# A change to a kernel

A Trainium2 kernel in raw Bass. Each change is traced through the code before it is run; then its result is given, and at the end why.

## The inputs

From the reference program:

~~~python
kernel_name = 'mk_macaron_d2_jaxref_r8_a78b52'
~~~

The reference program's inputs, by name, type and shape:

~~~text
L0_attn_x: float32 [16, 256, 128]
L0_attn_qkv_w: float32 [384, 128]
L0_attn_qkv_b: float32 [384]
L0_attn_out_w: float32 [128, 128]
L0_attn_out_b: float32 [128]
L0_ffn_wqkv: float32 [2, 128, 1536]
L0_ffn_q_scale: float32 [2, 64]
L0_ffn_k_scale: float32 [2, 64]
L0_ffn_wo: float32 [2, 512, 128]
L0_ffn_ln_g: float32 [2, 128]
L0_ffn_ln_b: float32 [2, 128]
L0_ffn_w1: float32 [2, 128, 682]
L0_ffn_b1: float32 [2, 682]
L0_ffn_w2: float32 [2, 341, 128]
L0_ffn_b2: float32 [2, 128]
L1_attn_qkv_weight: float32 [384, 128]
L1_attn_proj_weight: float32 [128, 128]
L1_attn_proj_bias: float32 [128]
L1_ffn_wr: float32 [128, 8]
L1_ffn_br: float32 [8]
L1_ffn_w1: float32 [8, 128, 512]
L1_ffn_b1: float32 [8, 512]
L1_ffn_w2: float32 [8, 512, 128]
L1_ffn_b2: float32 [8, 128]
~~~

## The kernel

This version passes the check below. Parts that the changes do not touch are left out, as marked.

~~~python
from contextlib import ExitStack
import numpy as np
import concourse.bass as bass
from concourse import mybir
F32 = mybir.dt.float32
F32R = mybir.dt.float32r
BF16 = mybir.dt.bfloat16
ALU = mybir.AluOpType
ACT = mybir.ActivationFunctionType
AX = mybir.AxisListType.X
SEQS, T, D = 16, 256, 128
LANES = 2
TURNS = SEQS // LANES
TILES = T // 128
P = 128
HEADS, DH, WIN = 8, 64, 64
INNER = HEADS * DH
HID = int(D * 4 * 2 / 3)
HC = 3
DEPTH = 2
QK_SCALE = 8.0
ST_HEADS = ((0, 2), (1, 3), (0, 2, 4, 6), (4, 6), (5, 7), (1, 3, 5, 7))
J0W, J1W = 192, 128
JW = J0W + J1W
AH, ADH = 16, 8
SLOT = 32
O_TILE = (AH - 1) * (ADH + 1) + P
ROW_POS, ROW_ONE, ROW_MHI, ROW_MLO = 24, 25, 26, 27
NE, EF = 8, 512
EC = EF // P
LH = 32
LDH = D // LH
EPS = 1e-5
MASKED = -1e30
LN_SET = "natural_log_exp_and_others"
LN_RATE = dict(x_in=1, mean_ready=1, centered=1, squared=1, var_ready=1, log_var=1, rstd=1, normed=1)
LAYER_RATE = dict(
# ... lines 38 to 42 left out
def ffn_rates():
    r = {k: v * DEPTH for k, v in LAYER_RATE.items()}
    for k, v in LN_RATE.items():
        r[k] = v * (1 + DEPTH)
    r["x_in"] = 1
    r["x_out"] = 1
    return r
ATTN_RATE = LN_RATE | dict(
# ... lines 51 to 53 left out
MOE_RATE = LN_RATE | dict(
    h_hi=1, h_lo=1, qk_ready=1, ss=1, ss_max=1, t_cos=1, t_sin=1, t_sum=1, qk_rot=1, qkT_ready=1, mT_sb=1,
    mT_ready=1, up_ready=NE, gelu_sb=NE, u_hi=NE, u_lo=NE, down_ready=NE, u_sb=NE + 1, oT_ready=1, x_out=1)
LIN_RATE = LN_RATE | dict(
    h_hi=1, h_lo=1, qk_ready=1, v_ready=1, qT_sb=1, v_sb=1, s_ready=1, m_hi=1, m_lo=1, o_ready=1,
    t_sum=1, o_rec=1, o_sb=1, oT_hi=1, oT_lo=1, proj_ready=1, x_out=1)
PHASES = [("ffn", ffn_rates()), ("attn", ATTN_RATE), ("ffn", ffn_rates()),
          ("moe", MOE_RATE), ("lin", LIN_RATE), ("moe", MOE_RATE)]
def shape_constants():
# ... lines 63 to 102 left out
    order = np.tile(np.arange(NE, 0, -1), (P, TILES))
# ... lines 104 to 112 left out
def build(nc, io, at):
    ctx = ExitStack()
    with ctx:
        def sb(name, shape, dt=F32, on=ctx):
            return on.enter_context(nc.sbuf_tensor(name, shape, dt))
        def sem(name):
            return ctx.enter_context(nc.semaphore(name))
        lanes = range(LANES)
        R = [ctx.enter_context(nc.psum_tensor(f"psum{L}", [P, 4, 512], F32)) for L in lanes]
        X = sb("x_all", [P, SEQS, T])
        Xl = [sb(f"x{L}", [P, T]) for L in lanes]
        Y = [sb(f"y{L}", [P, T + 1]) for L in lanes]
        cen = [sb(f"centered{L}", [P, T]) for L in lanes]
# ... lines 126 to 129 left out
        A = [w[:, 0:2048] for w in work]
        B = [w[:, 2048:4096] for w in work]
        C = [w[:, 4096:6144] for w in work]
# ... lines 133 to 136 left out
        PT = [w[:, 2048:2048 + HEADS * JW].rearrange("p (h i) -> p h i", h=HEADS) for w in work]
        q_par = [(w[:, 0:1024].rearrange("p (c t) -> p c t", c=4), w[:, 4608:5632].rearrange("p (c t) -> p c t", c=4))
                 for w in work]
        O = [w[:, 0:TILES * INNER] for w in work]
        U = [w[:, 2048:2048 + HC * T].rearrange("p (c t) -> p c t", c=HC) for w in work]
        G = [w[:, 2816:2816 + HC * T].rearrange("p (c t) -> p c t", c=HC) for w in work]
        ones = sb("mean_weights", [P, P])
        one_col = sb("one_col", [P, 2])
        eps = sb("eps", [P, 1])
# ... lines 146 to 172 left out
        AW = 4 * P * 2 + 2 * P
        LW = 4 * P
        FW = 3 * INNER + 4 * P + 2 * HC * P + HC * P
        aw_hi, aw_lo = sb("attn_w_hi", [P, AW], F32R), sb("attn_w_lo", [P, AW], F32R)
        N_STAGE = at["slope_eye"][1]
        with ExitStack() as early:
            stage = sb("stage", [P, N_STAGE], on=early)
            scl = sb("scales", [P, DEPTH, 2, 2, DH], on=early)
            raw_small = sb("raw_small", [P, AW], on=early)
        hh = [sb(f"h_hi{L}", [P, T], F32R) for L in lanes]
        hl = [sb(f"h_lo{L}", [P, T], F32R) for L in lanes]
        oh = [sb(f"o_hi{L}", [P, 4, T], F32R) for L in lanes]
        ol = [sb(f"o_lo{L}", [P, 4, T], F32R) for L in lanes]
        with ExitStack() as ffn_only:
# ... lines 187 to 190 left out
            V = [w[:, 0:TILES * HEADS * (DH + 1)].rearrange("p (t h d) -> p t h d", t=TILES, h=HEADS) for w in Vw]
# ... lines 192 to 200 left out
        raw_lin = work[0][:, NE * EF:NE * EF + LW]
        part = lambda name: stage[:, at[name][0]:at[name][1]]
        raw_e = [work[L][:, 0:NE * EF].rearrange("p (e f) -> p e f", e=NE) for L in lanes]
        S = {name: [sem(f"{name}{L}") for L in lanes] for name in sorted(set().union(*[r for _, r in PHASES]))}
# ... lines 205 to 208 left out
        xo_ready, xo_sb, stored = sem("xo_ready"), sem("xo_sb"), sem("stored")
        def counter(ph, turn):
            base = {n: sum(r.get(n, 0) for _, r in PHASES[:ph]) * TURNS for n in S}
            base["x_out"] += 1
            rate = PHASES[ph][1]
            def value(name, k=1):
                return turn * rate[name] + (base[name] + k)
            return value
        def st_task(L, k):
            hs = ST_HEADS[k]
            lo, hi, w = (J0W, JW, J1W) if len(hs) == 4 else (0, J0W, J0W)
            return (PT[L][:, hs[0]:hs[-1] + 1:2, lo:hi],
                    R[L][:, k % 4, 0:len(hs) * w].rearrange("p (h i) -> p h i", h=len(hs)))
        def APT(L, t):
            return C[L][:, (t % 4) * 512:(t % 4 + 1) * 512]
        def AV(L):
            return Vw[L][:, 0:TILES * AH * (ADH + 1)]\
                .rearrange("p (t h d) -> p t h d", t=TILES, h=AH)
        def EG(L):
            return A[L][:, 0:EC * T].rearrange("p (c t) -> p c t", c=EC)
        def ffn_turns(engine, ph, slot):
            def body(turn, follows):
                v = counter(ph, turn)
                nxt = lambda name, k=1: v(name, k + PHASES[ph][1][name])
                slot((1, 0, v, turn), (0, 0, v, turn))
                slot((0, 1, v, turn), (1, 0, v, turn))
                slot((1, 1, v, turn), (0, 1, v, turn))
                slot((0, 0, nxt, turn + 1) if follows else None, (1, 1, v, turn))
            slot((0, 0, counter(ph, 0), 0), None)
            with engine.Fori(0, TURNS - 1) as turn:
                body(turn, True)
            body(TURNS - 1, False)
        block_ = ctx.enter_context(nc.Block())
        N_C = 8 + 12
        N_SMALL = 26
        @block_.sync
        def _(sp):
            x_t = io["x"].rearrange("b (n p) d -> p (b n) d", p=P)
# ... lines 247 to 261 left out
            for L in lanes:
                v = counter(3, 0)
                sp.wait_ge(S["x_out"][L], v("x_out", 0))
            sp.dma_start(raw_e[0], io["ew1"].rearrange("e h f -> h e f")).then_inc(ew_loaded, 16)
            sp.dma_start(raw_e[1].rearrange("p e (c n) -> p e c n", c=EC),
# ... lines 267 to 275 left out
            def load(dst, src):
                nonlocal n
                n += 1
                eng.dma_start(dst, src, allow_slow_non_contiguous=True).then_inc(small_loaded, 16)
# ... lines 280 to 300 left out
        def const(name):
            return io["consts"][:, at[name][0]:at[name][1]]
        @block_.gpsimd
        def _(pool):
# ... lines 305 to 308 left out
            load_small(pool)
            pool.memset(ones[:, :], 1.0 / D).then_inc(ready, 1)
            pool.memset(one_col[:, :], 1.0).then_inc(ready, 1)
            pool.memset(eps[:, :], EPS).then_inc(ready, 1)
            pool.memset(half_ln[:, :], float(8.0 * np.log(2.0))).then_inc(ready, 1)
            for L in lanes:
                pool.memset(Y[L][:, :], 0.0).then_inc(S["x_out"][L], 1)
                pool.memset(Vw[L][:, :], 1.0).then_inc(ready, 1)
            def ffn(ph):
                with pool.Fori(0, TURNS) as turn:
                    v = counter(ph, turn)
                    for l in range(DEPTH):
                        for L in lanes:
                            a = A[L].rearrange("p (g h d) -> p g h d", g=4, h=HEADS)
                            b = B[L].rearrange("p (g h d) -> p g h d", g=4, h=HEADS)
                            t = tab[:, l, 1, :, :, :].rearrange("p a b d -> p (a b) d")
                            pool.wait_ge(S["qk_sb"][L], v("qk_sb", l + 1))
                            for g in range(4):
                                for s in range(2):
                                    o_, i_ = slice(32 * s, 32 * s + 32), slice(32 - 32 * s, 64 - 32 * s)
                                    last = pool.tensor_tensor(
                                        b[:, g, :, o_], a[:, g, :, i_],
                                        t[:, g, o_].unsqueeze(1).to_broadcast([P, HEADS, 32]), ALU.mult)
                            last.then_inc(S["t_sin"][L], 1)
# ... lines 333 to 335 left out
        def _(act):
            def ln_stages(v, k, L, src_free=None):
                act.wait_ge(S["centered"][L], v("centered", k))
                act.activation(sqr[L][:, :], cen[L][:, :], ACT.Square).then_inc(S["squared"][L], 1)
            def ln_rstd(v, k, L, bank=3):
                act.wait_ge(S["var_ready"][L], v("var_ready", k))
                act.activation(lnv[L][:, :], R[L][:, bank, T:2 * T], ACT.Ln, bias=eps[:, 0:1])\
                    .then_inc(S["log_var"][L], 1)
                act.wait_ge(S["log_var"][L], v("log_var", k))
                act.activation(rst[L][:, :], lnv[L][:, :], ACT.Exp, scale=-0.5).then_inc(S["rstd"][L], 1)
            def layer_norm(v, k):
                for L in lanes:
                    ln_stages(v, k, L)
                for L in lanes:
                    ln_rstd(v, k, L)
            def ffn_slot(first, second):
                if first:
                    L, l, v, turn = first
                    if l == 0:
                        ln_stages(v, 1, L)
                if second:
                    exps(second, range(3, 4))
                if first:
                    if l == 0:
                        ln_rstd(v, 1, L)
                    act.wait_ge(S["qk_ready"][L], v("qk_ready", l + 1))
                    act.activation(A[L], R[L][:, :, :].rearrange("p b n -> p (b n)"), ACT.Copy)\
                        .then_inc(S["qk_sb"][L], 1)
                    act.wait_ge(S["qk_sb"][L], v("qk_sb", l + 1))
                    act.activation(sqs[:, :], A[L], ACT.Square).then_inc(S["sq_sb"][L], 1)
                if second:
                    exps(second, range(4, 6))
                if first:
                    act.wait_ge(S["v_ready"][L], v("v_ready", l + 1))
                    act.activation(V[L][:, :, :, 0:DH],
                                   R[L][:, 0:2, :].rearrange("p t (h d) -> p t h d", h=HEADS), ACT.Copy)\
                        .then_inc(S["v_sb"][L], 1)
                    act.wait_ge(S["ss_max"][L], v("ss_max", l + 1))
                    act.activation(sm[L][:, 64:96], sm[L][:, 32:64], ACT.Ln, scale=65536.0)\
                        .then_inc(S["ln_ss"][L], 1)
                    act.wait_ge(S["ln_ss"][L], v("ln_ss", l + 1))
                    act.activation(sm[L][:, 96:128], sm[L][:, 64:96], ACT.Exp, scale=-0.5,
                                   bias=half_ln[:, 0:1]).then_inc(S["rnorm"][L], 1)
                    act.wait_ge(S["qkT_ready"][L], v("qkT_ready", l + 1))
                    for g in range(2):
                        last = act.activation(q_par[L][g].rearrange("p c t -> p (c t)"),
                                              R[L][:, 2:4, :].rearrange("p b n -> p (b n)"), ACT.Copy,
                                              scale=parity[:, g:g + 1])
                    last.then_inc(S["qT_sb"][L], 1)
                if second:
                    M, m, w, _ = second
                    act.wait_ge(S["oT_ready"][M], w("oT_ready", m + 1))
                    act.activation(oh[M][:, :, :].rearrange("p c t -> p (c t)"),
                                   R[M][:, 0:2, :].rearrange("p b n -> p (b n)"), ACT.Copy)\
                        .then_inc(S["oT_hi"][M], 1)
                    ln_stages(w, 2 + m, M)
                    ln_rstd(w, 2 + m, M)
                if first:
                    exps(first, range(0, 2))
                if second:
                    act.wait_ge(S["up_ready"][M], w("up_ready", m + 1))
                    for c in range(HC):
                        last = act.activation(G[M][:, c, :], R[M][:, 2 + c // 2, (c % 2) * T:(c % 2 + 1) * T],
                                              ACT.Gelu, bias=b1[:, m, HC + c:HC + c + 1])
                    last.then_inc(S["gelu_sb"][M], 1)
                    act.preload_act_table_set(LN_SET)
                if first:
                    exps(first, range(2, 3))
            def exps(second, banks):
                M, m, w, _ = second
                for k in banks:
                    act.wait_ge(S["st_ready"][M], w("st_ready", 6 * m + k + 1))
                    dst, src = st_task(M, k)
                    act.activation(dst, src, ACT.Exp).then_inc(S["p_sb"][M], 1)
            def ffn(ph):
                act.preload_act_table_set(LN_SET)
                ffn_turns(act, ph, ffn_slot)
            def attn(ph):
                with act.Fori(0, TURNS) as turn:
                    v = counter(ph, turn)
                    layer_norm(v, 1)
                    for L in lanes:
                        for g, src in ((0, A), (1, B)):
                            act.wait_ge(S["t_cos"][L], v("t_cos", g + 1))
                            act.activation(ol[L][:, :, :].rearrange("p c t -> p (c t)") if g == 0 else
                                           oh[L][:, :, :].rearrange("p c t -> p (c t)"),
                                           src[L][:, 0:1024], ACT.Copy).then_inc(S["qT_sb"][L], 1)
                    for t in range(AH):
                        for L in lanes:
                            act.wait_ge(S["st_ready"][L], v("st_ready", t + 1))
                            if t >= 4:
                                act.wait_ge(S["o_ready"][L], v("o_ready", t - 3))
                            act.activation(APT(L, t), R[L][:, t % 3, :], ACT.Exp).then_inc(S["p_sb"][L], 1)
                    for L in lanes:
                        act.wait_ge(S["oT_ready"][L], v("oT_ready", 1))
                        act.activation(hh[L][:, :], R[L][:, 0, 0:T], ACT.Copy).then_inc(S["oT_hi"][L], 1)
            def moe(ph):
                with act.Fori(0, TURNS) as turn:
                    v = counter(ph, turn)
                    act.preload_act_table_set(LN_SET)
                    layer_norm(v, 1)
# ... lines 437 to 445 left out
            def lin(ph):
                with act.Fori(0, TURNS) as turn:
                    v = counter(ph, turn)
                    act.preload_act_table_set(LN_SET)
                    layer_norm(v, 1)
                    for L in lanes:
                        act.wait_ge(S["qk_ready"][L], v("qk_ready", 1))
                        act.activation(A[L][:, 0:T], R[L][:, 0, 0:T], ACT.Relu).then_inc(S["qT_sb"][L], 1)
                        act.wait_ge(S["v_ready"][L], v("v_ready", 1))
                        act.activation(A[L][:, T:3 * T], R[L][:, 1, :], ACT.Relu).then_inc(S["v_sb"][L], 1)
            def load(dst, src):
                act.dma_start(dst, src, allow_slow_non_contiguous=True).then_inc(c_loaded, 16)
            load(eye[:, :], const("eye"))
            load(stage[:, :], io["consts"][:, 0:N_STAGE])
            load(Tk[:, :, :].rearrange("p c t -> p (c t)"), const("kc"))
            load(lo_q[:, :], const("lo_q"))
# ... lines 462 to 480 left out
        def _(dve):
            steps = [0]
            def link(ins):
                steps[0] += 1
                ins.then_inc(chain, 1)
                dve.wait_ge(chain, steps[0])
            def split(hi, lo, src):
                link(dve.tensor_copy(hi, src))
                return dve.tensor_tensor(lo, src, hi.bitcast(F32), ALU.subtract)
            dve.wait_ge(c_loaded, 16 * N_C)
            link(dve.tensor_copy(eyeb[:, :], eye[:, :]))
# ... lines 492 to 509 left out
            link(split(aw_hi[:, :], aw_lo[:, :], raw_small[:, :]))
            link(dve.tensor_scalar(bq[:, :], bq[:, :], float(ADH) ** -0.5, None, ALU.mult))
            for c in range(4):
                link(dve.tensor_scalar(Tq[:, c, :], part("qc"), bq[:, c:c + 1], None, ALU.add))
                link(dve.tensor_scalar(Tk[:, c, :], Tk[:, c, :], bk[:, c:c + 1], None, ALU.add))
            dve.wait_ge(w_loaded, 16 * 7 * DEPTH)
            for l in range(DEPTH):
# ... lines 517 to 519 left out
                w1r = raw_rest[l][:, o2 - o1:o3 - o1]
                link(dve.tensor_scalar(w1r, w1r, lng[:, l:l + 1], None, ALU.mult))
                last = split(fw_hi[:, l, o1:FW], fw_lo[:, l, o1:FW], raw_rest[l])
                if l < DEPTH - 1:
# ... lines 524 to 526 left out
            dve.wait_ge(ready, 6)
            def x_in(v, turn):
                for L in lanes:
                    dve.wait_ge(S["x_out"][L], v("x_out", 0))
                    dve.tensor_copy(Xl[L][:, :], X[:, turn * LANES + L, :]).then_inc(S["x_in"][L], 1)
            def center(v, k, L, src):
                dve.wait_ge(S["mean_ready"][L], v("mean_ready", k))
                dve.tensor_tensor(cen[L][:, :], src, R[L][:, 3, 0:T], ALU.subtract).then_inc(S["centered"][L], 1)
            def halves(L):
                return ((slice(0, 64), slice(0, T)), (slice(64, P), slice(1, T + 1)))
            def normed_split(v, k, kh, L):
                dve.wait_ge(S["rstd"][L], v("rstd", k))
                dve.tensor_tensor(cen[L][:, :], cen[L][:, :], rst[L][:, :], ALU.mult).then_inc(S["normed"][L], 1)
                dve.wait_ge(S["normed"][L], v("normed", k))
                dve.tensor_copy(hh[L][:, :], cen[L][:, :]).then_inc(S["h_hi"][L], 1)
                dve.wait_ge(S["h_hi"][L], v("h_hi", kh))
                dve.tensor_tensor(hl[L][:, :], cen[L][:, :], hh[L][:, :].bitcast(F32), ALU.subtract)\
                    .then_inc(S["h_lo"][L], 1)
            def ffn_slot(first, second):
                if first:
                    L, l, v, turn = first
                    if l == 0:
                        dve.wait_ge(S["x_out"][L], v("x_out", 0))
                        dve.tensor_copy(Xl[L][:, :], X[:, turn * LANES + L, :]).then_inc(S["x_in"][L], 1)
                        dve.wait_ge(S["x_in"][L], v("x_in"))
                        center(v, 1, L, Xl[L][:, :])
                        dve.wait_ge(S["rstd"][L], v("rstd", 1))
                        for r, c in halves(L):
                            last = dve.tensor_tensor(Y[L][r, c], cen[L][r, :], rst[L][r, :], ALU.mult)
                        last.then_inc(S["normed"][L], 1)
                        dve.wait_ge(S["normed"][L], v("normed", 1))
                    else:
                        dve.wait_ge(S["resid2"][L], v("resid2", l))
                    dve.tensor_copy(hh[L][:, :], Y[L][:, 0:T]).then_inc(S["h_hi"][L], 1)
                    dve.wait_ge(S["h_hi"][L], v("h_hi", 2 * l + 1))
                    dve.tensor_tensor(hl[L][:, :], Y[L][:, 0:T], hh[L][:, :].bitcast(F32), ALU.subtract)\
                        .then_inc(S["h_lo"][L], 1)
                    a = A[L].rearrange("p (g h d) -> p g h d", g=4, h=HEADS)
                    c_ = C[L].rearrange("p (g h d) -> p g h d", g=4, h=HEADS)
# ... lines 566 to 572 left out
                    dve.wait_ge(S["ss"][L], v("ss", l + 1))
                    dve.tensor_scalar(sm[L][:, 32:64], sm[L][:, 0:32], 1e-24, None, ALU.max)\
                        .then_inc(S["ss_max"][L], 1)
                    dve.wait_ge(S["t_sin"][L], v("t_sin", l + 1))
# ... lines 577 to 602 left out
                if second:
                    dve.wait_ge(S["oT_hi"][M], w("oT_hi", m + 1))
                    dve.tensor_tensor(ol[M][:, :, :].rearrange("p c t -> p (c t)"),
                                      R[M][:, 0:2, :].rearrange("p b n -> p (b n)"),
                                      oh[M][:, :, :].rearrange("p c t -> p (c t)").bitcast(F32),
                                      ALU.subtract).then_inc(S["oT_lo"][M], 1)
                if first:
                    row_maxima(first, 0)
                if second:
                    dve.wait_ge(S["proj_ready"][M], w("proj_ready", m + 1))
                    for r, c in halves(M):
                        last = dve.tensor_tensor(Y[M][r, c], Y[M][r, c], R[M][r, 2, 0:T], ALU.add)
                    last.then_inc(S["resid"][M], 1)
                if first:
                    row_maxima(first, 1)
                if second:
                    dve.wait_ge(S["resid"][M], w("resid", m + 1))
                    center(w, 2 + m, M, Y[M][:, 0:T])
                if first:
                    row_maxima(first, 2)
                    dve.wait_ge(S["s_max"][L], v("s_max", 3 * l + 3))
                    mx = sm[L][:, 128:144].rearrange("p (t h) -> p t h", t=TILES)
                    dve.tensor_copy(mneg[L][:, :, 0:HEADS], mx).then_inc(S["m_hi"][L], 1)
                    dve.wait_ge(S["m_hi"][L], v("m_hi", l + 1))
                    dve.tensor_tensor(mneg[L][:, :, HEADS:2 * HEADS], mx, mneg[L][:, :, 0:HEADS],
                                      ALU.subtract).then_inc(S["m_lo"][L], 1)
                if first:
                    dve.wait_ge(S["mT_ready"][L], v("mT_ready", l + 1))
                    dve.tensor_copy(mT[L][0:2 * HEADS, :], R[L][0:2 * HEADS, 2, 0:T]).then_inc(S["mT_sb"][L], 1)
                if second:
                    normed_split(w, 2 + m, 2 * m + 2, M)
                    dve.wait_ge(S["gelu_sb"][M], w("gelu_sb", m + 1))
                    for c in range(HC):
                        last = dve.scalar_tensor_tensor(
                            out=U[M][:, c, :], in0=R[M][:, c // 2, (c % 2) * T:(c % 2 + 1) * T],
                            scalar=b1[:, m, c:c + 1], in1=G[M][:, c, :], op0=ALU.add, op1=ALU.mult)
                    last.then_inc(S["u_sb"][M], 1)
                    dve.wait_ge(S["u_sb"][M], w("u_sb", m + 1))
                    dve.tensor_copy(oh[M][:, 0:HC, :], U[M][:, :, :]).then_inc(S["u_hi"][M], 1)
                    dve.wait_ge(S["u_hi"][M], w("u_hi", m + 1))
                    dve.tensor_tensor(ol[M][:, 0:HC, :], U[M][:, :, :], oh[M][:, 0:HC, :].bitcast(F32),
                                      ALU.subtract).then_inc(S["u_lo"][M], 1)
                    dve.wait_ge(S["down_ready"][M], w("down_ready", m + 1))
                    for r, c in halves(M):
                        last = dve.scalar_tensor_tensor(
                            out=Y[M][r, c], in0=R[M][r, 0, 0:T], scalar=b2[r, m:m + 1], in1=Y[M][r, c],
                            op0=ALU.add, op1=ALU.add)
                    last.then_inc(S["resid2"][M], 1)
                    if m == DEPTH - 1:
                        dve.wait_ge(S["resid2"][M], w("resid2", DEPTH))
                        for r, c in halves(M):
                            last = dve.scalar_tensor_tensor(
                                out=X[r, turn * LANES + M, :], in0=Y[M][r, c], scalar=0.5, in1=Xl[M][r, :],
                                op0=ALU.mult, op1=ALU.add)
                        last.then_inc(S["x_out"][M], 1)
            def row_maxima(first, g):
                L, l, v, _ = first
                dve.wait_ge(S["s_ready"][L], v("s_ready", 3 * l + g + 1))
                if g == 0:
                    dst, src = sm[L][:, 128:136], R[L][:, 0:2, :].rearrange("p b (h j) -> p b h j", h=4)
                    dst = dst.rearrange("p (h b) -> p b h", b=2)
                else:
                    b_ = 2 if g == 1 else 0
                    dst = sm[L][:, 132 + 4 * g:136 + 4 * g].rearrange("p (h b) -> p b h", b=2)
                    src = R[L][:, b_:b_ + 2, 0:2 * J0W].rearrange("p b (h j) -> p b h j", h=2)
                dve.tensor_reduce(dst, src, AX, ALU.max, negate=True).then_inc(S["s_max"][L], 1)
            def ffn(ph):
                ffn_turns(dve, ph, ffn_slot)
            def ln_front(ph, v, turn):
                x_in(v, turn)
                for L in lanes:
                    dve.wait_ge(S["x_in"][L], v("x_in"))
                    center(v, 1, L, Xl[L][:, :])
                for L in lanes:
                    normed_split(v, 1, 1, L)
            def attn(ph):
                with dve.Fori(0, TURNS) as turn:
                    v = counter(ph, turn)
                    ln_front(ph, v, turn)
                    for L in lanes:
# ... lines 683 to 706 left out
                    for L in lanes:
# ... lines 708 to 711 left out
                        dve.tensor_tensor(mpad[L][:, :, :, ROW_MLO], mx, mpad[L][:, :, :, ROW_MHI],
                                          ALU.subtract).then_inc(S["m_lo"][L], 1)
                    for L in lanes:
                        dve.wait_ge(S["mT_ready"][L], v("mT_ready"))
# ... lines 716 to 732 left out
                    for L in lanes:
                        dve.wait_ge(S["oT_hi"][L], v("oT_hi"))
                        dve.tensor_tensor(hl[L][:, :], R[L][:, 0, 0:T], hh[L][:, :].bitcast(F32), ALU.subtract)\
                            .then_inc(S["oT_lo"][L], 1)
                    for L in lanes:
                        dve.wait_ge(S["proj_ready"][L], v("proj_ready"))
                        dve.scalar_tensor_tensor(out=X[:, turn * LANES + L, :], in0=R[L][:, 1, 0:T], scalar=ab[:, 0:1],
                                                 in1=Xl[L][:, :], op0=ALU.add, op1=ALU.add).then_inc(S["x_out"][L], 1)
            def moe(ph):
                with dve.Fori(0, TURNS) as turn:
                    v = counter(ph, turn)
                    ln_front(ph, v, turn)
                    for L in lanes:
# ... lines 746 to 766 left out
                    for e in range(NE):
                        for L in lanes:
# ... lines 769 to 772 left out
                            dve.wait_ge(S["u_hi"][L], v("u_hi", e + 1))
                            dve.tensor_tensor(ol[L][:, :, :], EG(L), oh[L][:, :, :].bitcast(F32), ALU.subtract)\
                                .then_inc(S["u_lo"][L], 1)
                        for L in lanes:
# ... lines 777 to 785 left out
                    for L in lanes:
                        dve.wait_ge(S["oT_ready"][L], v("oT_ready"))
                        dve.scalar_tensor_tensor(out=X[:, turn * LANES + L, :], in0=R[L][:, 3, 0:T], scalar=0.5,
                                                 in1=Xl[L][:, :], op0=ALU.mult, op1=ALU.add)\
                            .then_inc(S["x_out"][L], 1)
            def lin(ph):
                with dve.Fori(0, TURNS) as turn:
                    v = counter(ph, turn)
                    ln_front(ph, v, turn)
                    for L in lanes:
                        dve.wait_ge(S["s_ready"][L], v("s_ready"))
                        dve.tensor_tensor(B[L][:, 0:P], R[L][:, 2, 0:P], block[:, :], ALU.mult).then_inc(S["m_hi"][L], 1)
                        dve.tensor_scalar(B[L][:, P:2 * P], block[:, :], R[L][:, 2, P:P + 1], None, ALU.mult)\
                            .then_inc(S["m_lo"][L], 1)
                    for L in lanes:
                        dve.wait_ge(S["o_ready"][L], v("o_ready"))
                        dve.tensor_scalar(B[L][:, T:2 * T], R[L][:, 3, T:2 * T], 1e-15, None, ALU.add)\
                            .then_inc(S["t_sum"][L], 1)
                        dve.wait_ge(S["t_sum"][L], v("t_sum"))
# ... lines 805 to 811 left out
                        dve.tensor_tensor(ol[L][:, 0, :], B[L][:, 3 * T:4 * T], oh[L][:, 0, :].bitcast(F32),
                                          ALU.subtract).then_inc(S["oT_lo"][L], 1)
                    for L in lanes:
                        dve.wait_ge(S["proj_ready"][L], v("proj_ready"))
                        dve.scalar_tensor_tensor(out=X[:, turn * LANES + L, :], in0=R[L][:, 0, 0:T], scalar=lb_[:, 0:1],
                                                 in1=Xl[L][:, :], op0=ALU.add, op1=ALU.add).then_inc(S["x_out"][L], 1)
            ffn(0)
            for L in lanes:
# ... lines 820 to 837 left out
        def _(pe):
            def three(out, w_hi, w_lo, x_hi, x_lo, first, last):
                pe.matmul(out, w_hi, x_hi, start=first, stop=False)
                pe.matmul(out, w_lo, x_hi, start=False, stop=False)
                return pe.matmul(out, w_hi, x_lo, start=False, stop=last)
            def mean(v, k, L, src):
                pe.matmul(R[L][:, 3, 0:T], ones[:, :], src, start=True, stop=True).then_inc(S["mean_ready"][L], 1)
            def var(v, k, L):
                pe.wait_ge(S["squared"][L], v("squared", k))
                pe.matmul(R[L][:, 3, T:2 * T], ones[:, :], sqr[L][:, :], start=True, stop=True)\
                    .then_inc(S["var_ready"][L], 1)
            def outer_norm(v):
                for L in lanes:
                    pe.wait_ge(S["x_in"][L], v("x_in"))
                    mean(v, 1, L, Xl[L][:, :])
                for L in lanes:
                    var(v, 1, L)
            pe.wait_ge(c_loaded, 16 * N_C)
            for q in range(8):
# ... lines 857 to 861 left out
            pe.wait_ge(w_loaded, 16 * 7 * DEPTH)
            pe.wait_ge(small_loaded, 16 * N_SMALL)
            pe.wait_ge(xT_sb, 8)
            for l in range(DEPTH):
                for c in range(2 * HC):
                    a = o2 - o1 + c * P
                    last = pe.matmul(R[0][:, l, c:c + 1], raw_rest[l][:, a:a + P], lnb[:, l:l + 1], start=True, stop=True)
                last.then_inc(lbw, 1)
            pe.wait_ge(fold, 1)
            def ffn_slot(first, second):
                if first:
                    L, l, v, _ = first
                    wh, wl = fw_hi[:, l, :], fw_lo[:, l, :]
                    if l == 0:
                        pe.wait_ge(S["x_in"][L], v("x_in"))
                        mean(v, 1, L, Xl[L][:, :])
                if second:
                    transposed_scores(second, range(3, 4))
                if first:
                    if l == 0:
                        var(v, 1, L)
                    pe.wait_ge(S["h_lo"][L], v("h_lo", 2 * l + 1))
                    for t in range(TILES):
                        ts_ = slice(t * P, (t + 1) * P)
                        for g in range(2):
                            ws = slice(g * INNER, (g + 1) * INNER)
                            last = three(R[L][:, 2 * t + g, :], hh[L][:, ts_], hl[L][:, ts_], wh[:, ws], wl[:, ws],
                                         True, True)
                    last.then_inc(S["qk_ready"][L], 1)
                if second:
# ... lines 892 to 941 left out
                if second:
                    pe.wait_ge(S["resid"][M], w("resid", m + 1))
                    mean(w, 2 + m, M, Y[M][:, 0:T])
                if first:
                    scores(first, 2)
                if second:
                    var(w, 2 + m, M)
                if first:
                    pe.wait_ge(S["m_lo"][L], v("m_lo", l + 1))
                    for t in range(TILES):
                        last = pe.matmul(R[L][0:2 * HEADS, 2, t * P:(t + 1) * P], mneg[L][:, t, :], eyeb[:, :],
                                         start=True, stop=True)
                    last.then_inc(S["mT_ready"][L], 1)
                    transposed_scores(first, range(0, 2))
                if second:
                    pe.wait_ge(S["h_lo"][M], w("h_lo", 2 * m + 2))
                    for c in range(2 * HC):
                        ws = slice(o2 + c * P, o2 + (c + 1) * P)
                        g, cc = c // HC, c % HC
                        last = three(R[M][:, 2 * g + cc // 2, (cc % 2) * T:(cc % 2 + 1) * T], wh2[:, ws], wl2[:, ws],
                                     hh[M][:, :], hl[M][:, :], True, True)
                    last.then_inc(S["up_ready"][M], 1)
                if first:
                    transposed_scores(first, range(2, 3))
                if second:
                    pe.wait_ge(S["u_lo"][M], w("u_lo", m + 1))
                    for c in range(HC):
                        ws = slice(o3 + c * P, o3 + (c + 1) * P)
                        last = three(R[M][:, 0, 0:T], wh2[:, ws], wl2[:, ws], oh[M][:, c, :], ol[M][:, c, :],
                                     c == 0, c == HC - 1)
                    last.then_inc(S["down_ready"][M], 1)
            def scores(first, g):
                L, l, v, _ = first
                if g == 0:
                    pe.wait_ge(S["k_bf"][L], v("k_bf", l + 1))
                    pe.wait_ge(S["q_bf"][L], v("q_bf", l + 1))
                    w, per, hs, bank, m, tq, k0 = P, 4, range(8), 0, ms0, 0, 0
                else:
                    if g == 2:
                        pe.wait_ge(S["s_max"][L], v("s_max", 3 * l + 1))
                    w, per, tq, k0, m = J0W, 2, 1, WIN, ms1
                    bank, hs = (2, range(4)) if g == 1 else (0, range(4, 8))
                for i, h in enumerate(hs):
                    b_, o = bank + i % 2, (i // 2) * w
# ... lines 986 to 994 left out
            def transposed_scores(second, banks):
                M, m_, w_, _ = second
                if 0 in banks:
                    pe.wait_ge(S["mT_sb"][M], w_("mT_sb", m_ + 1))
                for k in banks:
                    if k >= 4:
                        pe.wait_ge(S["p_sb"][M], w_("p_sb", 6 * m_ + k - 3))
                    hs = ST_HEADS[k]
                    jt = len(hs) // 4
                    w, i0, m = (J1W, P, mst1) if jt else (J0W, 0, mst0)
                    for i, h in enumerate(hs):
                        pe.matmul(R[M][:, k % 4, i * w:(i + 1) * w], sel[:, h, :], mT[M][:, i0:i0 + w],
                                  start=i == 0, stop=False, skip_group_check=True)
                    pe.matmul(R[M][:, k % 4, 0:len(hs) * w], eyeb[:, :],
                              m.unsqueeze(1).to_broadcast([P, len(hs), w]), start=False, stop=False,
                              skip_group_check=True)
                    for i, h in enumerate(hs):
                        last = pe.matmul(R[M][:, k % 4, i * w:(i + 1) * w],
                                         qkT[M][:, 1, h // 2, jt * P:(jt + 1) * P],
                                         q_par[M][h % 2][:, h // 2, i0:i0 + w], start=False, stop=True,
                                         skip_group_check=True)
                    last.then_inc(S["st_ready"][M], 1)
            def ffn(ph):
                ffn_turns(pe, ph, ffn_slot)
            def attn(ph):
                wq, wk, wv, wo = 0, 4 * P, 8 * P, 9 * P
                with pe.Fori(0, TURNS) as turn:
                    v = counter(ph, turn)
                    outer_norm(v)
                    for L in lanes:
                        pe.wait_ge(S["h_lo"][L], v("h_lo"))
                        for g, w in enumerate((wq, wk)):
                            for c in range(4):
# ... lines 1028 to 1038 left out
                    for q in range(4):
                        for L in lanes:
                            if q == 0:
                                pe.wait_ge(S["v_sb"][L], v("v_sb"))
                            else:
                                pe.wait_ge(S["s_max"][L], v("s_max", q))
                            for s in range(4):
# ... lines 1046 to 1103 left out
            def moe(ph):
                with pe.Fori(0, TURNS) as turn:
                    v = counter(ph, turn)
                    outer_norm(v)
                    for L in lanes:
                        pe.wait_ge(S["h_lo"][L], v("h_lo"))
                        for t in range(TILES):
                            last = pe.matmul(R[L][:, 3, t * NE:(t + 1) * NE], cen[L][:, t * P:(t + 1) * P], wr[:, :],
                                             start=True, stop=True)
                        last.then_inc(S["qk_ready"][L], 1)
# ... lines 1114 to 1150 left out
            def lin(ph):
                wq, wkv, wp = 0, P, 3 * P
                with pe.Fori(0, TURNS) as turn:
                    v = counter(ph, turn)
                    outer_norm(v)
                    for L in lanes:
                        pe.wait_ge(S["h_lo"][L], v("h_lo"))
                        three(R[L][:, 0, 0:T], lw_hi[:, wq:wq + P], lw_lo[:, wq:wq + P], hh[L][:, :], hl[L][:, :],
                              True, True).then_inc(S["qk_ready"][L], 1)
# ... lines 1160 to 1189 left out
            for L in lanes:
                pe.wait_ge(S["x_out"][L], counter(len(PHASES) - 1, TURNS)("x_out", 0))
            for q in range(8):
                for n in range(4):
# ... lines 1194 to 1197 left out
def kernel(**inputs):
# ... lines 1199 to 1222 left out
    io = {k: nc.dram_tensor(f"in_{k}", a.shape, F32, kind="ExternalInput").ap() for k, a in arrays.items()}
    io["out"] = nc.dram_tensor("out_0", (SEQS, T, D), F32, kind="ExternalOutput").ap()
# ... lines 1225 to 1228 left out
~~~

## The check

Each version is built for the chip and then run in the instruction-level simulator with its race detector on. The run must end, and the outputs must be finite and agree with the reference within bounds. A version can fail by a data race, a semaphore race, a deadlock, NaN or inf, wrong values, a read of memory that it has not written, or a refusal by the build. The simulator fills memory that was never written with NaN and refuses most reads of bytes that still belong to an earlier tile.

## Change 1, to the kernel above

~~~diff
--- before.py
+++ after.py
@@ -226,15 +226,20 @@
                 .rearrange("p (t h d) -> p t h d", t=TILES, h=AH)
         def EG(L):
             return A[L][:, 0:EC * T].rearrange("p (c t) -> p c t", c=EC)
-        def ffn_turns(engine, ph, slot):
+        def ffn_turns(engine, ph, outer, slot):
             def body(turn, follows):
                 v = counter(ph, turn)
                 nxt = lambda name, k=1: v(name, k + PHASES[ph][1][name])
-                slot((1, 0, v, turn), (0, 0, v, turn))
-                slot((0, 1, v, turn), (1, 0, v, turn))
-                slot((1, 1, v, turn), (0, 1, v, turn))
-                slot((0, 0, nxt, turn + 1) if follows else None, (1, 1, v, turn))
-            slot((0, 0, counter(ph, 0), 0), None)
+                ahead = [(L, ph, nxt, turn + 1) if follows else None for L in lanes]
+                slot((1, 0, v, turn), (0, 0, v, turn), None)
+                slot((0, 1, v, turn), (1, 0, v, turn), None)
+                slot((1, 1, v, turn), (0, 1, v, turn), ahead[0])
+                slot((0, 0, nxt, turn + 1) if follows else None, (1, 1, v, turn), ahead[1])
+            v = counter(ph, 0)
+            for L in lanes:
+                for stage in outer:
+                    stage((L, ph, v, 0))
+            slot((0, 0, v, 0), None, None)
             with engine.Fori(0, TURNS - 1) as turn:
                 body(turn, True)
             body(TURNS - 1, False)
@@ -348,16 +353,11 @@
                     ln_stages(v, k, L)
                 for L in lanes:
                     ln_rstd(v, k, L)
-            def ffn_slot(first, second):
-                if first:
-                    L, l, v, turn = first
-                    if l == 0:
-                        ln_stages(v, 1, L)
+            def ffn_slot(first, second, ahead):
                 if second:
                     exps(second, range(3, 4))
                 if first:
-                    if l == 0:
-                        ln_rstd(v, 1, L)
+                    L, l, v, _ = first
                     act.wait_ge(S["qk_ready"][L], v("qk_ready", l + 1))
                     act.activation(A[L], R[L][:, :, :].rearrange("p b n -> p (b n)"), ACT.Copy)\
                         .then_inc(S["qk_sb"][L], 1)
@@ -392,6 +392,8 @@
                     ln_rstd(w, 2 + m, M)
                 if first:
                     exps(first, range(0, 2))
+                if ahead:
+                    outer_square(ahead)
                 if second:
                     act.wait_ge(S["up_ready"][M], w("up_ready", m + 1))
                     for c in range(HC):
@@ -401,6 +403,14 @@
                     act.preload_act_table_set(LN_SET)
                 if first:
                     exps(first, range(2, 3))
+                if ahead:
+                    outer_rstd(ahead)
+            def outer_square(ahead):
+                L, _, v, _ = ahead
+                ln_stages(v, 1, L)
+            def outer_rstd(ahead):
+                L, _, v, _ = ahead
+                ln_rstd(v, 1, L)
             def exps(second, banks):
                 M, m, w, _ = second
                 for k in banks:
@@ -409,7 +419,7 @@
                     act.activation(dst, src, ACT.Exp).then_inc(S["p_sb"][M], 1)
             def ffn(ph):
                 act.preload_act_table_set(LN_SET)
-                ffn_turns(act, ph, ffn_slot)
+                ffn_turns(act, ph, (outer_square, outer_rstd), ffn_slot)
             def attn(ph):
                 with act.Fori(0, TURNS) as turn:
                     v = counter(ph, turn)
@@ -542,14 +552,11 @@
                 dve.wait_ge(S["h_hi"][L], v("h_hi", kh))
                 dve.tensor_tensor(hl[L][:, :], cen[L][:, :], hh[L][:, :].bitcast(F32), ALU.subtract)\
                     .then_inc(S["h_lo"][L], 1)
-            def ffn_slot(first, second):
+            def ffn_slot(first, second, ahead):
                 if first:
                     L, l, v, turn = first
                     if l == 0:
                         dve.wait_ge(S["x_out"][L], v("x_out", 0))
-                        dve.tensor_copy(Xl[L][:, :], X[:, turn * LANES + L, :]).then_inc(S["x_in"][L], 1)
-                        dve.wait_ge(S["x_in"][L], v("x_in"))
-                        center(v, 1, L, Xl[L][:, :])
                         dve.wait_ge(S["rstd"][L], v("rstd", 1))
                         for r, c in halves(L):
                             last = dve.tensor_tensor(Y[L][r, c], cen[L][r, :], rst[L][r, :], ALU.mult)
@@ -618,6 +625,8 @@
                 if second:
                     dve.wait_ge(S["resid"][M], w("resid", m + 1))
                     center(w, 2 + m, M, Y[M][:, 0:T])
+                if ahead:
+                    outer_x(ahead)
                 if first:
                     row_maxima(first, 2)
                     dve.wait_ge(S["s_max"][L], v("s_max", 3 * l + 3))
@@ -631,6 +640,10 @@
                     dve.tensor_copy(mT[L][0:2 * HEADS, :], R[L][0:2 * HEADS, 2, 0:T]).then_inc(S["mT_sb"][L], 1)
                 if second:
                     normed_split(w, 2 + m, 2 * m + 2, M)
+                if ahead:
+                    dve.wait_ge(S["h_lo"][M], w("h_lo", 2 * m + 2))
+                    outer_center(ahead)
+                if second:
                     dve.wait_ge(S["gelu_sb"][M], w("gelu_sb", m + 1))
                     for c in range(HC):
                         last = dve.scalar_tensor_tensor(
@@ -652,7 +665,8 @@
                         dve.wait_ge(S["resid2"][M], w("resid2", DEPTH))
                         for r, c in halves(M):
                             last = dve.scalar_tensor_tensor(
-                                out=X[r, turn * LANES + M, :], in0=Y[M][r, c], scalar=0.5, in1=Xl[M][r, :],
+                                out=X[r, turn * LANES + M, :], in0=Y[M][r, c], scalar=0.5,
+                                in1=X[r, turn * LANES + M, :],
                                 op0=ALU.mult, op1=ALU.add)
                         last.then_inc(S["x_out"][M], 1)
             def row_maxima(first, g):
@@ -666,8 +680,18 @@
                     dst = sm[L][:, 132 + 4 * g:136 + 4 * g].rearrange("p (h b) -> p b h", b=2)
                     src = R[L][:, b_:b_ + 2, 0:2 * J0W].rearrange("p b (h j) -> p b h j", h=2)
                 dve.tensor_reduce(dst, src, AX, ALU.max, negate=True).then_inc(S["s_max"][L], 1)
+            def outer_x(ahead):
+                L, ph, _, turn = ahead
+                dve.wait_ge(S["x_out"][L], counter(ph, 0)("x_out", 0))
+                dve.tensor_copy(Xl[L][:, :], X[:, turn * LANES + L, :]).then_inc(S["x_in"][L], 1)
+            def outer_center(ahead):
+                L, _, v, _ = ahead
+                dve.wait_ge(S["x_in"][L], v("x_in"))
+                dve.wait_ge(S["mean_ready"][L], v("mean_ready", 1))
+                dve.tensor_tensor(cen[L][:, :], Xl[L][:, :], R[L][:, 1, T:2 * T], ALU.subtract)\
+                    .then_inc(S["centered"][L], 1)
             def ffn(ph):
-                ffn_turns(dve, ph, ffn_slot)
+                ffn_turns(dve, ph, (outer_x, outer_center), ffn_slot)
             def ln_front(ph, v, turn):
                 x_in(v, turn)
                 for L in lanes:
@@ -868,18 +892,13 @@
                     last = pe.matmul(R[0][:, l, c:c + 1], raw_rest[l][:, a:a + P], lnb[:, l:l + 1], start=True, stop=True)
                 last.then_inc(lbw, 1)
             pe.wait_ge(fold, 1)
-            def ffn_slot(first, second):
+            def ffn_slot(first, second, ahead):
                 if first:
                     L, l, v, _ = first
                     wh, wl = fw_hi[:, l, :], fw_lo[:, l, :]
-                    if l == 0:
-                        pe.wait_ge(S["x_in"][L], v("x_in"))
-                        mean(v, 1, L, Xl[L][:, :])
                 if second:
                     transposed_scores(second, range(3, 4))
                 if first:
-                    if l == 0:
-                        var(v, 1, L)
                     pe.wait_ge(S["h_lo"][L], v("h_lo", 2 * l + 1))
                     for t in range(TILES):
                         ts_ = slice(t * P, (t + 1) * P)
@@ -952,12 +971,17 @@
                         last = pe.matmul(R[L][0:2 * HEADS, 2, t * P:(t + 1) * P], mneg[L][:, t, :], eyeb[:, :],
                                          start=True, stop=True)
                     last.then_inc(S["mT_ready"][L], 1)
+                if ahead:
+                    outer_mean(ahead)
+                if first:
                     transposed_scores(first, range(0, 2))
                 if second:
                     pe.wait_ge(S["h_lo"][M], w("h_lo", 2 * m + 2))
                     for c in range(2 * HC):
                         ws = slice(o2 + c * P, o2 + (c + 1) * P)
                         g, cc = c // HC, c % HC
+                        if ahead and c == 2:
+                            pe.wait_ge(S["centered"][M], ahead[2]("centered", 1))
                         last = three(R[M][:, 2 * g + cc // 2, (cc % 2) * T:(cc % 2 + 1) * T], wh2[:, ws], wl2[:, ws],
                                      hh[M][:, :], hl[M][:, :], True, True)
                     last.then_inc(S["up_ready"][M], 1)
@@ -965,6 +989,8 @@
                     transposed_scores(first, range(2, 3))
                 if second:
                     pe.wait_ge(S["u_lo"][M], w("u_lo", m + 1))
+                    if ahead:
+                        outer_var(ahead)
                     for c in range(HC):
                         ws = slice(o3 + c * P, o3 + (c + 1) * P)
                         last = three(R[M][:, 0, 0:T], wh2[:, ws], wl2[:, ws], oh[M][:, c, :], ol[M][:, c, :],
@@ -1014,8 +1040,16 @@
                                          q_par[M][h % 2][:, h // 2, i0:i0 + w], start=False, stop=True,
                                          skip_group_check=True)
                     last.then_inc(S["st_ready"][M], 1)
+            def outer_mean(ahead):
+                L, _, v, _ = ahead
+                pe.wait_ge(S["x_in"][L], v("x_in"))
+                pe.matmul(R[L][:, 1, T:2 * T], ones[:, :], Xl[L][:, :], start=True, stop=True)\
+                    .then_inc(S["mean_ready"][L], 1)
+            def outer_var(ahead):
+                L, _, v, _ = ahead
+                var(v, 1, L)
             def ffn(ph):
-                ffn_turns(pe, ph, ffn_slot)
+                ffn_turns(pe, ph, (outer_mean, outer_var), ffn_slot)
             def attn(ph):
                 wq, wk, wv, wo = 0, 4 * P, 8 * P, 9 * P
                 with pe.Fori(0, TURNS) as turn:
~~~

### Trace

1. The hunks, in order.
- `ffn_turns`: takes `outer`; adds an `ahead` tuple `(L, ph, nxt, turn + 1)` to slots 3 and 4; adds a prologue running the outer stages for both lanes.
- ACT: the outer square and rstd leave the `l == 0` part and become `outer_square` (before gelu) and `outer_rstd` (end of slot). They touch `cen`, `sqr`, `lnv`, `rst` and bank 3.
- DVE: `Xl` copy and centring leave `l == 0`; `outer_x` follows `center(w, ...)`; `outer_center` follows `normed_split` and reads bank 1 columns T:2T. The final residual reads `X` instead of `Xl`.
- PE: `outer_mean` writes `R[L][:, 1, T:2 * T]`; a `centered` wait precedes c == 2; `outer_var` writes bank 3 T:2T after `u_lo`.

2. Which lanes meet? Slot 3 is first=(1,1), second=(0,1), ahead lane 0. Slot 4 is first=(0,0,nxt), second=(1,1), ahead lane 1. Ahead therefore always has lane M of `second`, so `S["centered"][M]` and `S["h_lo"][M]` name the right lane. With follows False both ahead entries are None.

3. Counts. `ffn_rates` gives the LN names 1 + DEPTH = 3 per turn, and `x_in` 1. Per lane the k = 1 items come once in the prologue and once in each of the seven loop trips (turns 0 to 6), 8 in all; body 7 adds none. That equals TURNS.
With base b, lane 0 in turn 0 has `centered` b+1 (prologue), b+2, b+3, then nxt("centered", 1) = b+4. In turn 3 the layer values are b+11 and b+12, and ahead gives b+13; turn 7 ends at b+24.
The order on each engine agrees: DVE `center(w, 2 + m, ...)` with m = 1 precedes `outer_center`; PE `mean`/`var` precede `outer_mean`/`outer_var`; ACT `ln_stages`/`ln_rstd` precede their outer counterparts. Each of these names is incremented on one engine, so no different increment meets a wait early.

4. Prologue. DVE runs x0, center0, x1, center1; PE mean0, var0, mean1, var1; ACT square0, rstd0, square1, rstd1. x0 → mean0 → center0 → square0 → var0 → rstd0 has no return edge, and lane 1 repeats it. `outer_x` waits `counter(ph, 0)("x_out", 0)`: for phase 0 this is 1, met by the memset of `Y`; for phase 2 it covers every earlier phase's turn of that lane. The attn result's read of bank 1 carries that `x_out`, so `x_in` orders the new mean behind it.
For phase 0, PE waits `fold` and then `x_in` before touching R[0] bank 1, where the `lbw` matmul wrote for l = 1. The reader's exact lines are left out; no fault is visible.

5. Is `Xl` overwritten while it is still needed? Its former late reader was the residual, now `in1=X[r, turn * LANES + M, :]`. That row is what `outer_x` copied, and it is written in this phase only by that same instruction, element onto element. The remaining readers are PE mean, finished before `wait_ge(S["mean_ready"]...)` passes, and DVE `outer_center`, whose completion is forced by `centered` → square → rstd before the lane's `Y` is made. A turn later the copy is safe.
The index is the same as the output's, already used for the stores. Partition starts for `Y[M][r, c]` and `X[r, ...]` are both 0 or both 64, so the two-input quadrant condition is kept.

6. PSUM bank 1 at `outer_mean`. R[M] banks 0:2 held oT, read by ACT for `oT_hi` and by DVE for `oT_lo`. DVE waits `oT_hi` before its read; the later `resid` follows `proj_ready`. The projection's operand wait is in left-out lines, but DVE issues the oT read before `resid`, before `center` and before `outer_x`, with intervening semaphore waits and consumer work. PE waits on the resulting `x_in`. No reader of bank 1 remains on the printed path.

7. Does the up projection collide with the DVE read of that mean? c = 0 and 1 go to bank 0; c = 2 goes to bank 1 columns 0:T. The Trainium skill's PSUM page states that two engines on one bank and quadrant collide even at disjoint columns. Here `pe.wait_ge(S["centered"][M], ahead[2]("centered", 1))` stands before c == 2, and `centered` is incremented by the reading instruction itself. Closed. c = 2's `start=True` clears bits only, and the mean has no later consumer.

8. Does that wait make a cycle? DVE order is `outer_x`, row_maxima 2, m_hi, m_lo, mT, `normed_split`, `outer_center`, gelu wait. PE order is mean(w), scores 2, var(w), m_lo wait, mT, `outer_mean`, st 0..1, h_lo wait, up.
`outer_x` precedes m_lo, so `outer_mean` is fed. `outer_center` needs only `h_lo`, `x_in` and `mean_ready`, and stands before the gelu wait. ACT's `outer_square` stands before `up_ready`, but needs only `centered`, which does not need up. `exps(first, range(0, 2))` before it needs st 0..1, issued before up. No cycle.

9. `cen`, `sqr` and `rst`. `outer_center` overwrites `cen[M]` after the `h_lo` wait, so the last DVE reader has finished; ACT's square of the layer fed the rstd already waited. `sqr[M]` was read by var(w), whose `var_ready` ACT waited in `ln_rstd`. `rst[M]` was read by normed, complete before `centered`, and `outer_rstd` comes later in that chain.
Do the values survive until `Y` is formed? Lane 0: ahead in slot 3, consumed at the start of slot 4, where LN work is lane 1's. Lane 1: ahead in slot 4, consumed in the next slot 1, where LN work is lane 0's. The declarations of `rst`, `sqr` and `lnv` are left out, so an alias cannot be excluded by them; none is shown.

10. Bank 3 at `outer_var`. Gelu reads banks 2 and 3 on ACT, and `gelu_sb` → u → `u_lo` precedes the PE wait. ACT's earlier Ln on T:2T preceded `rstd` and `h_lo`. ACT then reads the new variance while PE does the down projection in bank 0 and DVE reads bank 0.
Could the next slot write bank 3 of this lane? `transposed_scores(second, range(3, 4))` is the other lane. The lane's next four-bank qk write waits `h_lo`, after DVE's `rstd` wait. Closed.
ACT `outer_rstd` waits for PE's `outer_var`, whose `u_lo` comes after ACT has issued gelu; no cycle. It also follows `preload_act_table_set(LN_SET)`.

11. Removed waits. At `l == 0` the DVE keeps `x_out` and `rstd`; `rstd` implies `centered` and `x_in`. PE loses its `x_in` wait but keeps `h_lo`. In a lane's later turns `hh`/`hl` are overwritten at `l == 0` only after the `down_ready` wait, behind the up matmuls on PE.
On ACT, `L, l, v, _ = first` still precedes its uses. Every helper is bound before `ffn` runs, and the three printed callers of `ffn_turns` pass `outer`.

12. Forecast: the counts, bank turnover and lifetimes close. The riskiest new access is the DVE read of R[M] bank 1 T:2T beside the up projection, closed by the PE `centered` wait before c == 2. What remains is the left-out declarations and middle lines of the slot. A pass is expected.

Verdict before the run: it passes the check (chance of passing: 87 in 100).

### Result

The version passed the check.

## Why change 1 passed

A near version failed with a data race:

~~~text
PsumBankConflict: PSUM bank conflict (core 0): DVE READ(psum0) and the earlier PE WRITE(psum0) both use PSUM bank 1, partitions 0-31, and nothing orders them: the earlier instruction is PE instruction #606 and engine DVE is only synchronized with PE instructions through #587.
Prior Instruction I-4500 :  PE Matmult out=[dt.float32@psum0_set+512:[[2048, 128], [1, 256]]] in=[dt.float32r@h_lo0_set:[[256, 128], [1, 256]], dt.float32r@ffn_w_hi_set+5504:[[6400, 128], [1, 128]]] start_tensor_calc=False stop_tensor_calc=True tile_size=(128, 128) tile_position=(0, 0) 
[cut]
~~~

From that version to this one:

~~~diff
--- before.py
+++ after.py
@@ -981,4 +981,6 @@
                         ws = slice(o2 + c * P, o2 + (c + 1) * P)
                         g, cc = c // HC, c % HC
+                        if ahead and c == 2:
+                            pe.wait_ge(S["centered"][M], ahead[2]("centered", 1))
                         last = three(R[M][:, 2 * g + cc // 2, (cc % 2) * T:(cc % 2 + 1) * T], wh2[:, ws], wl2[:, ws],
                                      hh[M][:, :], hl[M][:, :], True, True)
@@ -986,8 +988,8 @@
                 if first:
                     transposed_scores(first, range(2, 3))
-                if ahead:
-                    outer_var(ahead)
                 if second:
                     pe.wait_ge(S["u_lo"][M], w("u_lo", m + 1))
+                    if ahead:
+                        outer_var(ahead)
                     for c in range(HC):
                         ws = slice(o3 + c * P, o3 + (c + 1) * P)
~~~

The weakest place is the mean's new home. `outer_mean` writes `R[L][:, 1, T:2 * T]`, and `outer_center` on DVE reads it while PE goes on to the up projection. For `c == 2` the output is `R[M][:, 1, 0:T]`: other columns of the same bank. Without a wait, PE's only gate there is `h_lo`, which DVE raises just before `outer_center`.

The near version lacked `pe.wait_ge(S["centered"][M], ahead[2]("centered", 1))`. Its message names PE #606, writing `psum0_set+512` from `h_lo0_set` with stop set: the third matmul of `c == 2`. DVE was synchronized through #587. Between them, `transposed_scores(first, range(0, 2))` issues 5 + 5 matmuls and `c` = 0, 1, 2 issue 9, 19 in all, so #587 fits `outer_mean`. The cut message does not name the DVE instruction; `outer_center` is the likely one.

With the wait, the reading instruction's own increment precedes the write. The deciding rule stands in the message and in the Trainium skill's PSUM page: two engines on one bank and quadrant must be ordered, even at disjoint columns. The wait closes no cycle, because `outer_center` needs only `h_lo`, `x_in` and `mean_ready`. A run on a chip: not run.

The trace in hindsight. The forecast was right. Step 7 decided it: it named the `c == 2` write, the DVE read of bank 1 and the `centered` wait between them; the near run confirms that hazard. Step 8 gave the order that keeps this wait out of a cycle, and the pass agrees. Step 3's counts recompute: 8 outer norms per lane, b+13 ahead in turn 3, b+24 at the end. Steps 4, 6 and 9 rested partly on left-out lines: the `lbw` reader, the projection's waits and the declarations of `rst`, `sqr` and `lnv`. The pass settles those doubts for the simulator only.

To carry over. When an intermediate result moves into unused columns of a PSUM bank, find the next access by another engine anywhere in that bank and quadrant, and check that it waits for the reader's own increment or for a later one that follows from it. Then check that the reader does not depend on that access.
